# A change to a kernel

A Trainium2 kernel in raw Bass. Each change is traced through the code before it is run; then its result is given, and at the end why.

## The inputs

The reference program's inputs, by name, type and shape:

~~~text
x: float32 [8, 256, 512]
ctx_2048: float32 [8, 256, 512]
L0_xattn_Wh: float32 [4, 128, 128]
L0_xattn_wg_w: float32 [512, 512]
L0_xattn_wo_w: float32 [512, 512]
L0_xattn_gn_gamma: float32 [512]
L0_xattn_gn_beta: float32 [512]
L0_ffn_w1: float32 [1408, 512]
L0_ffn_w2: float32 [512, 1408]
L0_ffn_w3: float32 [1408, 512]
L1_xattn_Wi: float32 [1536, 16]
L1_xattn_bi: float32 [16]
L1_xattn_Wf: float32 [1536, 16]
L1_xattn_bf: float32 [16]
L1_xattn_ln_scale: float32 [512]
L1_ffn_norm_w: float32 [512]
L1_ffn_gate_w: float32 [32, 512]
L1_ffn_w13: float32 [32, 512, 512]
L1_ffn_w2: float32 [32, 256, 512]
L1_ffn_shared_gate_w: float32 [512, 256]
L1_ffn_shared_up_w: float32 [512, 256]
L1_ffn_shared_down_w: float32 [256, 512]
~~~

## The kernel

This version passes the check below. Parts that the changes do not touch are left out, as marked.

~~~python
from contextlib import ExitStack, contextmanager
import numpy as np
import concourse.bass as bass
from concourse import mybir
ALU = mybir.AluOpType
ACT = mybir.ActivationFunctionType
AX = mybir.AxisListType
F32 = mybir.dt.float32
F32R = mybir.dt.float32r
BF16 = mybir.dt.bfloat16
I32 = mybir.dt.int32
U32 = mybir.dt.uint32
ds = bass.ds
P = 128
B, S, D = 8, 256, 512
KD = D // P
CB = S // P
T = B * S
NT = T // P
LN_EPS = 1e-5
# ... lines 21 to 24 left out
KF = F0 // P
Q_EPS = 1e-5
ROUND = float(1.5 * 2 ** 23)
NH = 16
# ... lines 29 to 39 left out
class Steps:
    def __init__(self, eng, sem):
        self.eng, self.sem, self.n, self.base = eng, sem, 0, 0
# ... lines 43 to 45 left out
    def settle(self):
        self.eng.wait_ge(self.sem, self.base + self.n)
    def then(self, ins):
        self.did(ins)
        self.settle()
    @contextmanager
    def loop(self, lo, hi, per):
        before = self.n
        with self.eng.Fori(lo, hi) as i:
            self.base, self.n = (i - lo) * per + before, 0
            yield i
            assert self.n == per, f"{self.sem}: {self.n} steps in a round"
        self.base, self.n = 0, before + (hi - lo) * per
def shape_constants():
# ... lines 60 to 69 left out
    ident = np.eye(P, dtype=np.float32)
    future = np.where(r[:, None] <= r[None, :], 0.0, MASKED).astype(np.float32)
    before = (r[:, None] < r[None, :]).astype(np.float32)
# ... lines 73 to 78 left out
def program(nc, a, out, upto=99):
    with ExitStack() as top:
        held = [ExitStack(), []]
        def sem(name):
            held[1].append(held[0].enter_context(nc.semaphore(name)))
            return held[1][-1]
# ... lines 85 to 95 left out
        def scratch_dram(name, shape, dt=F32):
            return nc.dram_tensor(name, shape, dt, kind="Internal").ap()
        def psum(st, name, shape, dt=F32):
            return st.enter_context(nc.psum_tensor(name, shape, dt))
        def sbuf(st, name, shape, dt=F32):
            return st.enter_context(nc.sbuf_tensor(name, shape, dt))
        x = sbuf(top, "x_res", [P, NT, D])
        ident = sbuf(top, "ident", [P, P])
        powers = sbuf(top, "powers", [P, 2])
        x_rows = a["x"].rearrange("b (c p) d -> p (b c) d", p=P)
        y_d = [scratch_dram(f"y_d{s}", [T + P + NE, D]) for s in range(2)]
        ctx_rows = a["ctx_2048"].rearrange("b (c p) d -> p (b c) d", p=P)
        front = top.enter_context(ExitStack())
        early = (sbuf(front, "m_wraw", [P, 3 * KD, 2 * NH]), sbuf(front, "m_bias", [2 * NH, 1]),
                 sbuf(front, "ln_scale", [P, D]), sbuf(front, "future", [P, P]))
        kt_d = scratch_dram("kt_d", [B, P, KD * S])
        vc_d = scratch_dram("vc_d", [B, P, CB * D])
        with ExitStack() as st:
            tern = {n: sbuf(st, f"tern_{n}", [P, KF * D], BF16) for n in ("w1", "w3", "w2")}
            raw = sbuf(st, "raw", [P, KF * D])
            vt = sbuf(st, "v_rows", [P, NT, D])
# ... lines 117 to 125 stand in the diff
            rows = Rows(nc, front, sem, sbuf)
            with ExitStack() as st:
                mlstm(nc, st, sem, sbuf, psum, scratch_dram, a, x, ident, powers, early, tail, rows, kt_d, vc_d, upto)
        if upto >= 4:
            with ExitStack() as st:
                experts(nc, st, sem, sbuf, psum, scratch_dram, y_d, a, x, ident, powers, early[2], early[3], tail, rows, out)
# ... lines 132 to 139 left out
class Norm:
    def __init__(self, nc, st, sem, sbuf, name, lanes):
        self.nc = nc
        self.st6 = sbuf(st, f"{name}_st6", [P, lanes, 6])
        self.mv = sbuf(st, f"{name}_mv", [P, lanes, 2])
        self.ve = sbuf(st, f"{name}_ve", [P, lanes])
        self.rstd = sbuf(st, f"{name}_rstd", [P, lanes])
        self.var_ready = sem(f"{name}_var_ready")
        self.rstd_ready = sem(f"{name}_rstd_ready")
    def stats(self, steps, sources, eps):
        for c, src in enumerate(sources):
            steps.did(self.nc.vector.bn_stats(self.st6[:, c, :], src))
        steps.settle()
        self.nc.vector.tensor_copy(self.ve[:, 0:1], self.st6[:, 0, 0:1])
        for c in range(len(sources)):
            steps.did(self.nc.vector.bn_aggr(self.mv[:, c, :], self.st6[:, c, :]))
        steps.settle()
        self.nc.vector.tensor_scalar(self.ve[:, 0:len(sources)], self.mv[:, 0:len(sources), 1], eps, None,
                                     ALU.add).then_inc(self.var_ready, 1)
    def power(self, pool, powers, n, lanes):
        pool.wait_ge(self.var_ready, n)
        self.nc.gpsimd.tensor_tensor(self.rstd[:, 0:lanes], self.ve[:, 0:lanes],
                                     powers[:, 0:1].to_broadcast([P, lanes]), ALU.pow).then_inc(self.rstd_ready, 1)
class Turned:
    def __init__(self, sem, raw, vt):
        n = KF * D
# ... lines 166 to 175 stand in the diff
    rsum = sbuf(st, "rsum", [P, 3])
    wrec = sbuf(st, "wrec", [P, 3])
    raw_in = [sem(f"raw_in{j}") for j in range(3)]
    abs_done = sem("abs_done")
    pool_step = sem("r_pool_step")
    mean_ready = sem("mean_ready")
    names = ("w1", "w3", "w2")
    def load_raw(eng, j, dst):
        src = a[f"L0_ffn_{names[j]}"].rearrange("(j p) d -> p j d", p=P)
        eng.dma_start(dst[:].rearrange("p (j d) -> p j d", j=src.shape[1]), src).then_inc(raw_in[j], 16)
    def abs_sum(act, j, src):
        act.wait_ge(raw_in[j], 16)
        nc.scalar.activation(tern[names[j]][:], src[:], ACT.Abs, accum_out=rsum[:, j:j + 1]).then_inc(abs_done, 1)
    def mean(pool, steps, j):
        pool.wait_ge(abs_done, j + 1)
        m = w_mean[:, j:j + 1]
        steps.then(nc.gpsimd.partition_all_reduce(m, rsum[:, j:j + 1], P, bass.bass_isa.ReduceOp.add))
        steps.then(nc.gpsimd.tensor_scalar(m, m, 1.0 / (F0 * D), Q_EPS, ALU.mult, ALU.max))
        nc.gpsimd.tensor_tensor(wrec[:, j:j + 1], m, powers[:, 1:2], ALU.pow).then_inc(mean_ready, 1)
    def to_grid(steps, weights, start, n):
        cols = ds(start, n)
        for j, src in weights:
# ... lines 198 to 201 left out
        for j, src in weights:
# ... lines 203 to 206 left out
        for j, src in weights:
# ... lines 208 to 212 left out
    with ExitStack() as sa:
# ... lines 214 to 221 left out
        xn = sbuf(sa, "xn", [P, CB, D])
# ... lines 223 to 227 left out
        norm = Norm(nc, sa, sem, sbuf, "ln0", CB)
# ... lines 229 to 233 left out
        xn_ready, xt_ps, ct_ps, xt_sb, ct_sb = (sem(n) for n in ("xn_ready", "xt_ps", "ct_ps", "xt_sb", "ct_sb"))
# ... lines 235 to 239 left out
        def _(sp):
            sp.dma_start(x[:, 0:CB, :], x_rows[:, 0:CB, :]).then_inc(x_in[0], 16)
            sp.dma_start(ident[:], a["consts"][:, C_ID:C_ID + P]).then_inc(ident_in, 16)
            sp.dma_start(wh[:], a["L0_xattn_Wh"].rearrange("h d e -> d h e")).then_inc(wh_in, 16)
            sp.dma_start(cx[:, 0], ctx_rows[:, 0:CB, :]).then_inc(c_in[0], 16)
            sp.dma_start(wg[:], a["L0_xattn_wg_w"].rearrange("(k p) n -> p k n", p=P)).then_inc(wg_in, 16)
            sp.dma_start(x[:, CB:2 * CB, :], x_rows[:, CB:2 * CB, :]).then_inc(x_in[1], 16)
            sp.dma_start(cx[:, 1], ctx_rows[:, CB:2 * CB, :]).then_inc(c_in[1], 16)
# ... lines 248 to 256 left out
            with sp.Fori(0, B // 2 - 1) as i:
                for u in range(2):
                    at_b = 2 * CB * i + CB * (2 + u)
                    sp.wait_ge(x_in[u], 16 * i + 16)
                    sp.dma_start(x[:, ds(at_b, CB), :], x_rows[:, ds(at_b, CB), :]).then_inc(x_in[u], 16)
# ... lines 262 to 264 left out
                    sp.dma_start(cx[:, u], ctx_rows[:, ds(at_b, CB), :]).then_inc(c_in[u], 16)
# ... lines 266 to 273 left out
        def _(pool):
            steps = Steps(pool, pool_step)
            nc.gpsimd.memset(zeros[:], 0.0).then_inc(fill_done, 1)
            nc.gpsimd.memset(powers[:, 0:1], -0.5).then_inc(fill_done, 1)
            nc.gpsimd.memset(powers[:, 1:2], -1.0).then_inc(fill_done, 1)
# ... lines 279 to 287 left out
        def _(dve):
            steps = Steps(dve, dve_step)
            def normalise(b, i, u):
# ... lines 291 to 293 left out
                dve.wait_ge(norm.rstd_ready, b + 1)
                for c in range(CB):
                    nc.vector.tensor_scalar(xn[:, c, :], x[:, ds(CB * b + c, 1), :], norm.mv[:, c, 0:1],
                                            norm.rstd[:, c:c + 1], ALU.subtract, ALU.mult).then_inc(xn_ready, 1)
# ... lines 298 to 301 left out
            def centre(u):
# ... lines 303 to 305 left out
                nc.vector.tensor_tensor(heads, heads, vmean[:].unsqueeze(3).to_broadcast([P, CB, NH, DH]),
                                        ALU.subtract).then_inc(vc_ready, 1)
            def batch(b, u, nxt):
                dve.wait_ge(kt_out, 16 * b + 16)
                copies(b, ct_ps, None, (1, 3), lambda c: ct[:, :, c * P:(c + 1) * P], ct_sb)
                if nxt is not None:
                    normalise(b + 1, *nxt)
                for c in range(CB):
                    dve.wait_ge(v_ps, 2 * b + c + 1)
                    nc.vector.tensor_copy(vt[:, ds(CB * b + c, 1), :], ring[1 + c][:]).then_inc(v_sb, 1)
                centre(u)
# ... lines 317 to 321 left out
            dve.sem_inc(kt_out, 16)
# ... lines 323 to 338 left out
        def _(act):
            def batch(b):
                for c in range(CB):
                    act.wait_ge(xt_ps, 2 * b + c + 1)
                    nc.scalar.copy(xt[:, :, c * P:(c + 1) * P],
                                   ring[2 * c][:].rearrange("p (k n) -> p k n", n=P)).then_inc(xt_sb, 1)
                for c in range(CB):
                    act.wait_ge(q_ps, 2 * b + c + 1)
                    nc.scalar.copy(qt[:, :, c * P:(c + 1) * P],
                                   ring[(4, 0)[c]][:].rearrange("p (k n) -> p k n", n=P)).then_inc(q_sb, 1)
                for c in range(2):
                    act.wait_ge(w_ps, 2 * b + c + 1)
                    nc.scalar.activation(wt[:, 2 * c:2 * c + 2, ds(S * b, S)],
                                         ring[3 + c][:].rearrange("p (k n) -> p k n", n=S), ACT.Relu).then_inc(w_sb, 1)
# ... lines 353 to 358 left out
        def _(pe):
# ... lines 360 to 373 left out
            def turn(dst, src, done):
                for k in range(KD):
                    last = nc.tensor.transpose(dst[:, k * P:(k + 1) * P], src[:, k * P:(k + 1) * P], ident[:])
                last.then_inc(done, 1)
            def batch(b, i, u, first=False):
                for c in range(CB):
                    pe.wait_ge(xn_ready, 2 * b + c + 1)
# ... lines 381 to 420 left out
            with pe.Fori(1, B // 2) as i:
                batch(2 * i, i, 0)
                batch(2 * i + 1, i, 1)
    with ExitStack() as sb_:
# ... lines 425 to 430 left out
        o_bank = [psum(sb_, f"o_bank{c}", [P, D]) for c in range(CB)]
        y_bank = [psum(sb_, f"y_bank{c}", [P, D]) for c in range(CB)]
        p_bank = [psum(sb_, f"p_bank{c}", [P, D]) for c in range(CB)]
        m_bank = psum(sb_, "m_bank", [P, 2])
        norm = Norm(nc, sb_, sem, sbuf, "gn", CB)
        mean_ps, mean_sb, tern_ready = sem("mean_ps"), sem("mean_sb"), sem("tern_ready")
        wo_in, dve_step = sem("wo_in"), sem("gn_dve_step")
# ... lines 438 to 443 stand in the diff
            sp.dma_start(wo[:], a["L0_xattn_wo_w"].rearrange("(k p) n -> p k n", p=P)).then_inc(wo_in, 16)
            sp.dma_start(gam[:], a["L0_xattn_gn_gamma"].rearrange("(k p) -> p k", p=P),
                         allow_slow_non_contiguous=True).then_inc(wo_in, 16)
            sp.dma_start(bet[:], a["L0_xattn_gn_beta"].rearrange("(k p) -> p k", p=P),
                         allow_slow_non_contiguous=True).then_inc(wo_in, 16)
            load_raw(sp, 1, raw)
            load_raw(sp, 2, raw2)
            def turn_up(name, dst, done, j):
                sp.dma_start_transpose(dst[:, :, j * P:(j + 1) * P], tern[name][:, j * D:(j + 1) * D]).then_inc(done, 16)
            def turn_down(m):
                sp.dma_start_transpose(turned.w2t[:, :, m * P:(m + 1) * P],
                                       tern["w2"][:, m * F0:(m + 1) * F0]).then_inc(turned.w2_in, 16)
            sp.wait_ge(o_ps, CB * turned.first_batch_past[0])
            for j in range(KF):
                turn_up("w1", turned.w1t, turned.w1_in, j)
            sp.wait_ge(o_ps, CB * turned.first_batch_past[1])
            sp.wait_ge(tern_ready, 1)
            for j in range(KF // 2):
                turn_up("w3", turned.w3t, turned.w3_in, j)
# ... lines 463 to 481 stand in the diff
                    col = c * P
                    nc.tensor.matmul(o_bank[c][:, h * P:(h + 1) * P], at[:, h * S + col:h * S + col + P],
                                     vt[:, ds(CB * b, 1), h * P:(h + 1) * P], start=True, stop=False)
                    second = ones[:] if c == 0 else at[:, H0 * S + h * P:H0 * S + (h + 1) * P]
                    last = nc.tensor.matmul(o_bank[c][:, h * P:(h + 1) * P], second,
                                            vt[:, ds(CB * b + 1, 1), h * P:(h + 1) * P], start=False, stop=True)
                last.then_inc(o_ps, 1)
        @block.tensor
        def _(pe):
            def batch(b, first=False, final=False, with_means=False):
                for c in range(CB):
# ... lines 493 to 495 left out
                    for k in range(KD):
                        last = nc.tensor.transpose(y_bank[c][:, k * P:(k + 1) * P], y[:, c, k * P:(k + 1) * P], ident[:])
# ... lines 498 to 503 left out
                for c in range(CB):
                    pe.wait_ge(z_ready, 2 * b + c + 1)
                    if not first:
                        pe.wait_ge(x_added, 2 * b + c - 1)
# ... lines 508 to 516 left out
            batch(QUIET, with_means=True)
            with pe.Fori(QUIET + 1, B - 1) as b:
                batch(b)
            batch(B - 1, final=True)
        @block.scalar
        def _(act):
            def batch(b):
                for c in range(CB):
                    act.wait_ge(y_ps, 2 * b + c + 1)
                    for k in range(KD):
                        last = nc.scalar.activation(zt[:, c, k * P:(k + 1) * P], y_bank[c][:, k * P:(k + 1) * P],
                                                    ACT.Identity, bias=bet[:, k:k + 1], scale=gam[:, k:k + 1])
                    last.then_inc(y_scaled, 1)
            act.wait_ge(wo_in, 48)
            batch(0)
            def rest(lo, hi):
# ... lines 533 to 542 stand in the diff
            def normalise(b, between=None):
                dve.wait_ge(o_ps, 2 * b + CB)
                norm.stats(steps, [o_bank[c][:] for c in range(CB)], GN_EPS)
                if between:
                    between()
                dve.wait_ge(norm.rstd_ready, b + 1)
                for c in range(CB):
                    nc.vector.tensor_scalar(y[:, c, :], o_bank[c][:], norm.mv[:, c, 0:1], norm.rstd[:, c:c + 1],
                                            ALU.subtract, ALU.mult).then_inc(y_ready, 1)
            def gate(b):
                for c in range(CB):
                    dve.wait_ge(y_scaled, 2 * b + c + 1)
                    z = zt[:, c, :].rearrange("p (k n) -> p k n", n=P)
                    nc.vector.tensor_tensor(z, z, wt[:, :, ds(S * b + c * P, P)], ALU.mult).then_inc(z_ready, 1)
            def residual(b, c):
                dve.wait_ge(p_ps, 2 * b + c + 1)
                nc.vector.tensor_tensor(x[:, ds(CB * b + c, 1), :], x[:, ds(CB * b + c, 1), :], p_bank[c][:],
                                        ALU.add).then_inc(x_added, 1)
# ... lines 561 to 563 left out
            def ternary_piece(n):
# ... lines 565 to 567 left out
                nc.vector.tensor_scalar(tern[names[j]][:, cols], src[:, cols], -1.0, None, ALU.max).then_inc(tern_ready, 1)
            def means():
                dve.wait_ge(mean_ps, 1)
                nc.vector.tensor_scalar(w_mean[:, 1:3], m_bank[:], 1.0 / (F0 * D), Q_EPS, ALU.mult,
                                        ALU.max).then_inc(mean_sb, 1)
            def batch(b, piece=None):
                gate(b)
                if piece:
                    normalise(b + 1, between=lambda: ternary_piece(piece - 1))
                else:
                    normalise(b + 1)
                if piece == 0:
                    means()
                residual(b, 0)
                if piece is not None:
                    if piece == 0:
                        dve.wait_ge(mean_ready, 2)
                    to_grid(steps, *piece_of(piece))
                residual(b, 1)
# ... lines 587 to 609 stand in the diff
    hqt = sbuf(st, "f_hqt", [P, 2, KF, P], BF16)
    hbig = sbuf(st, "f_hbig", [P, 1])
    hscl = sbuf(st, "f_hscl", [P, 1])
    hdeq = sbuf(st, "f_hdeq", [P, 2])
    hd2 = sbuf(st, "f_hd2", [P, 2])
# ... lines 615 to 637 stand in the diff
        with eng(0, NT // 2 - 4) as i:
            for u in range(2):
                middle(2 * i + 4 + u, u, i + 2)
        for t in range(NT - 4, NT):
            last(t, t % 2, t // 2)
    @block.sync
    def _(sp):
        wraw, bias, lns, future = early
        for k, n in enumerate(("Wi", "Wf")):
            sp.dma_start(wraw[:, :, k * NH:(k + 1) * NH],
                         a["L1_xattn_" + n].rearrange("(k p) n -> p k n", p=P)).then_inc(early_in, 16)
        for k, n in enumerate(("bi", "bf")):
            sp.dma_start(bias[k * NH:(k + 1) * NH, :],
                         a["L1_xattn_" + n].rearrange("(p o) -> p o", o=1)).then_inc(early_in, 16)
# ... lines 652 to 661 stand in the diff
            sp.dma_start_transpose(hqt[:, par], hq[:, par]).then_inc(hqt_in[par], 16)
# ... lines 663 to 714 stand in the diff
    def _(pe):
        def up(par, bank, wgt, done):
            for n in range(3):
                lo, hi = 512 * n, min(512 * n + 512, F0)
                for k in range(KD):
                    last = nc.tensor.matmul(bank[:, n, 0:hi - lo], xqt[:, par, k, :], wgt[:, k, lo:hi],
                                            start=k == 0, stop=k == KD - 1)
            last.then_inc(done, 1)
        def down(t, par, m):
            pe.wait_ge(hqt_in[par], 16 * m + 16)
            after(pe, x_added, t - 1)
            for k in range(KF):
                last = nc.tensor.matmul(o_bank[par][:], hqt[:, par, k, :], w2t[:, k, :], start=k == 0, stop=k == KF - 1)
            last.then_inc(o_ps, 1)
        def tile(t, par, m):
            inner = not isinstance(t, int)
            first = not inner and t == 0
            pe.wait_ge(xqt_in[par], 16 * m + 16)
            after(pe, sil_ready, t)
            if first:
                pe.wait_ge(turned.w1_in, 16 * turned.turns["w1"])
            up(par, g_bank, w1t, g_ps)
            after(pe, u_used, t)
            if first:
                pe.wait_ge(turned.w3_in, 16 * turned.turns["w3"])
            up(par, u_bank, w3t, u_ps)
            if inner or t >= 2:
                if not inner and t == 2:
                    pe.wait_ge(turned.w2_in, 16 * turned.turns["w2"])
                down(t - 2, par, m - 1)
        tiles(pe.Fori, tile, tile, tile)
        for t in range(NT - 2, NT):
# ... lines 747 to 761 stand in the diff
        def silu(t, par):
            act.wait_ge(g_ps, t + 1)
            act.wait_ge(d_ready, t + 1)
            after(act, u_used, t)
            nc.scalar.activation(sil[:], g_bank[:].rearrange("p n f -> p (n f)")[:, 0:F0], ACT.Silu,
                                 scale=d13[:, par, 0:1]).then_inc(sil_ready, 1)
# ... lines 768 to 803 stand in the diff
            after(dve, hq_ready, t)
            nc.vector.scalar_tensor_tensor(hid[:], u_bank[:].rearrange("p n f -> p (n f)")[:, 0:F0],
# ... lines 806 to 812 stand in the diff
            integers(hq[:, par], hid, hq_ready)
        def residual(t, par):
            dve.wait_ge(hd_ready, t + 1)
            dve.wait_ge(o_ps, t + 1)
            row = x[:, ds(t, 1), :]
            nc.vector.scalar_tensor_tensor(row, o_bank[par][:], hd2[:, par:par + 1], row, ALU.mult, ALU.add).then_inc(x_added, 1)
# ... lines 819 to 837 stand in the diff
        residual(NT - 1, 1)
class Tail:
    W = DH + 1
    def __init__(self, st, sbuf):
        n = CB * NH
        self.all = sbuf(st, "tail", [P, 4096])
        at = [0]
        def take(size):
            at[0] += size
            return self.all[:, at[0] - size:at[0]]
        heads = lambda v: v.rearrange("p (c h e) -> p c h e", c=CB, h=NH)
        columns = lambda v: v.rearrange("p (c h) -> p c h", c=CB)
        self.raw, self.h, self.sq = heads(take(n * self.W)), heads(take(n * DH)), heads(take(n * DH))
        self.nrm, self.nrm2, self.var, self.rs, self.floor = (columns(take(n)) for _ in range(5))
        self.last_h = self.sq
        self.last_nrm, self.last_nrm2, self.last_var, self.last_rs = (columns(take(n)) for _ in range(4))
        self.gw = take(D)[0:NE]
class Rows:
    def __init__(self, nc, st, sem, sbuf):
        self.both = sbuf(st, "e_rows", [P, 4 * CB * D])
        self.xl, self.r = (self.both[:, 2 * CB * D * j:2 * CB * D * (j + 1)].rearrange("p (u c d) -> p u c d", u=2, c=CB)
                           for j in range(2))
        self.nw = sbuf(st, "norm_w", [P, D])
        self.nc = nc
        self.inverse = sbuf(st, "e_inverse", [P, CB])
        self.me, self.rr = (sbuf(st, "e_" + n, [P, 2, CB]) for n in ("me", "rr"))
        self.norm = Norm(nc, st, sem, sbuf, "ln3", CB)
        self.e_in, self.xl_ready, self.me_ready, self.rr_ready, self.r_ready = (
            sem("e_" + n) for n in ("in", "xl_ready", "me_ready", "rr_ready", "r_ready"))
    def stats(self, dve, steps, b, sources):
        self.norm.stats(steps, sources, LN_EPS)
        dve.wait_ge(self.norm.var_ready, b + 1)
        steps.then(self.nc.vector.reciprocal(self.inverse[:], self.norm.ve[:]))
        for c in range(CB):
            last = self.nc.vector.tensor_scalar(self.me[:, b % 2, c:c + 1], self.inverse[:, c:c + 1], self.norm.mv[:, c, 1:2], M_EPS,
                                                ALU.mult, ALU.add)
        last.then_inc(self.me_ready, 1)
# ... lines 875 to 879 left out
def mlstm(nc, st, sem, sbuf, psum, scratch_dram, a, x, ident, powers, early, tail, rows, kt_d, vc_d, upto):
# ... lines 881 to 886 left out
    wraw, bias, lns, future = early
    g_t = sbuf(st, "g_t", [P, CB, BH])
    xn = sbuf(st, "m_xn", [P, CB, D])
# ... lines 890 to 892 left out
    norms = [Norm(nc, st, sem, sbuf, f"ln2{u}", CB) for u in range(2)]
# ... lines 894 to 899 left out
    warm = sbuf(st, "h_warm", [P, 1])
# ... lines 901 to 914 left out
    w_sum, a_step, g_step, xn_ready, xt_ps, xt_sb, g_ps, g_sb = (
        sem("m_" + n) for n in ("w_sum", "a_step", "g_step", "xn_ready", "xt_ps", "xt_sb", "g_ps", "g_sb"))
# ... lines 917 to 925 left out
    spread = sem("h_spread")
    (fills, dve_step, g_staged, v_staged, masked, d_ready, qk_ps, c_ready, pv_ps, h_sb, h_read, scaled,
     sq_ready, var_ready, rs_ready, factor_ready, pool_step) = (
        sem("h_" + n) for n in ("fills", "dve_step", "g_staged", "v_staged", "masked", "d_ready", "qk_ps",
# ... lines 930 to 935 left out
    def after(eng, semaphore, value):
        if not isinstance(value, int) or value > 0:
            eng.wait_ge(semaphore, value)
# ... lines 939 to 947 left out
    def _(sp):
        def keys(b):
            sp.dma_start(ak[:, b % 2].rearrange("p k n -> p (k n)"),
                         kt_d[b:b + 1].rearrange("b p n -> p (b n)")).then_inc(kt_in[b % 2], 16)
# ... lines 952 to 962 left out
        def values(b, u):
            sp.dma_start(cx[:, u].rearrange("p c d -> p (c d)"),
                         vc_d[ds(b, 1)].rearrange("b p n -> p (b n)")).then_inc(v_ld[u], 16)
# ... lines 966 to 972 left out
        def scores(b, u):
            sp.dma_start(qt[:, u].rearrange("p k n -> p (k n)"),
                         qt_d[ds(b, 1)].rearrange("b p n -> p (b n)")).then_inc(qk_ld[u], 16)
            sp.dma_start(kt[:, u].rearrange("p k n -> p (k n)"),
                         kt_d[ds(b, 1)].rearrange("b p n -> p (b n)")).then_inc(qk_ld[u], 16)
        keys(0)
        keys(1)
        for b in range(B - 1):
            store_q(b)
            if b + 2 < B:
                sp.wait_ge(g_ps, b + 1)
# ... lines 984 to 993 left out
        sp.sem_inc(rows_ld[0][0], 16)
# ... lines 995 to 1002 left out
        with sp.Fori(0, B // 2 - 1) as i:
            for u in range(2):
# ... lines 1005 to 1007 left out
                sp.wait_ge(d_ready, NG * done + NG)
# ... lines 1009 to 1015 left out
    def _(pool):
        for b in range(B):
            norms[b % 2].power(pool, powers, b // 2 + 1, CB)
        steps = Steps(pool, pool_step)
# ... lines 1020 to 1025 left out
        def finish(b, u):
            weigh(b, u)
            pool.wait_ge(var_ready, OPEN + b + 1)
            nc.gpsimd.tensor_tensor(rs.rearrange("p c h -> p (c h)"), var.rearrange("p c h -> p (c h)"),
                                    powers[:, 0:1].to_broadcast([P, CB * NH]), ALU.pow).then_inc(rs_ready, 1)
# ... lines 1031 to 1037 left out
        for opened in (rs_ready, factor_ready, scaled):
            pool.sem_inc(opened, OPEN)
# ... lines 1040 to 1048 left out
    def _(act):
        steps = Steps(act, soft_step)
# ... lines 1051 to 1099 left out
        def batch(b, m, u, first=False, final=False):
# ... lines 1101 to 1137 left out
    def _(pe):
        def turn(b):
            u = b % 2
            for c in range(CB):
                pe.wait_ge(xn_ready, 2 * b + c + 1)
                if b >= 2:
                    pe.wait_ge(xt_sb, 2 * (b - 2) + c + 1)
                for k in range(KD):
                    last = nc.tensor.transpose(qk[:, 2 * u + c, k * P:(k + 1) * P], xn[:, c, k * P:(k + 1) * P], ident[:])
                last.then_inc(xt_ps, 1)
# ... lines 1148 to 1201 left out
        def batch(b, m, u, first=False):
            pe.wait_ge(qk_ld[u], 32 * m + 32)
            for k in range(NG):
                scores(b, k, u)
                if first and k == 1:
                    pe.wait_ge(g_sb, B)
                if k:
                    values(b, k - 1, u)
                elif not first:
                    values(b - 1, NG - 1, 1 - u)
            if first:
                turn_gates(1)
                turn_floors()
# ... lines 1215 to 1226 left out
    def _(dve):
        gate_steps = Steps(dve, g_step)
        def moments(b):
            norms[b % 2].stats(a_steps, [x[:, CB * b + c, :] for c in range(CB)], LN_EPS)
        def normalise(b):
            norm = norms[b % 2]
# ... lines 1233 to 1253 left out
        steps = Steps(dve, dve_step)
# ... lines 1255 to 1285 left out
        def scale(b):
# ... lines 1287 to 1305 left out
        def batch(b, m, u, first=False, final=False):
# ... lines 1307 to 1351 left out
def experts(nc, st, sem, sbuf, psum, scratch_dram, y_d, a, x, ident, powers, lns, count_row, tail, rows, out):
# ... lines 1353 to 1382 left out
    with ExitStack() as sr:
        logits = sbuf(sr, "logits", [P, NT, NE])
        xl, r, nw, rr, norm = rows.xl, rows.r, rows.nw, rows.rr, rows.norm
# ... lines 1386 to 1442 left out
        spare = sbuf(sr, "rt_spare", [P, 1])
# ... lines 1444 to 1462 left out
        gwt_ps, gwt_sb, r_ps, rt_sb, l_ps, l_sb, g_ps, u_ps, sil_ready, av_ready, d_ps, added = (
# ... lines 1464 to 1565 left out
        def _(act):
            def turned(b):
# ... lines 1568 to 1577 left out
            def hot(t):
# ... lines 1579 to 1583 left out
                nc.scalar.activation(ohs[:, q, :, 1, :], ohhi[:, t % HI_DEEP], ACT.Copy,
                                     scale=float(t - NT)).then_inc(hot_ready, 1)
# ... lines 1586 to 1614 left out
        def _(pe):
# ... lines 1616 to 1621 left out
            def turn(b):
                pe.wait_ge(r_ready, b + 1)
                if b:
                    pe.wait_ge(rt_sb, b)
                for c in range(CB):
                    for k in range(KD):
                        last = nc.tensor.transpose(tbank[c][:, k * P:(k + 1) * P], r[:, b % 2, c, k * P:(k + 1) * P], ident[:])
                last.then_inc(r_ps, 1)
# ... lines 1630 to 1736 left out
        def _(dve):
# ... lines 1738 to 1756 left out
            def moments(b):
                rows.stats(dve, steps, b, [x[:, CB * b + c, :] for c in range(CB)])
            def normal(b):
                dve.wait_ge(norm.rstd_ready, b + 1)
                if b >= 2:
                    dve.wait_ge(xl_out[b % 2], 16 * (b // 2))
                for c in range(CB):
                    last = nc.vector.tensor_scalar(xl[:, b % 2, c, :], x[:, CB * b + c, :], norm.mv[:, c, 0:1],
                                                   norm.rstd[:, c:c + 1], ALU.subtract, ALU.mult)
                last.then_inc(xl_ready, 1)
# ... lines 1767 to 1970 left out
    with ExitStack() as se:
        SPLIT = 4
# ... lines 1973 to 2086 left out
        def _(pe):
            def turn(n, q, s):
                pe.wait_ge(got[q][s], 16 * n + 16)
                for k in range(KD):
                    last = nc.tensor.transpose(xbank[s][:, k * P:(k + 1) * P], xg[q][s][:, k * P:(k + 1) * P], ident[:])
                last.then_inc(xt_ps, 1)
# ... lines 2093 to 2128 left out
            def rest(n, q, e, following=None):
                i = 2 * n + q
                turn_act(i, 0)
                if following:
                    turn(n + q, 1 - q, 0)
                    turn(n + q, 1 - q, 1)
                down(i, 0, e[0], between=lambda: turn_act(i, 1))
                down(i, 1, e[1])
                if following:
                    for s in range(2):
                        up(i + 1, s, following[s])
# ... lines 2140 to 2190 left out
        def _(act):
            def turned(i, q, s, first=False):
# ... lines 2193 to 2244 left out
        def _(dve):
            def lo_part(dst, src, hi):
                return nc.vector.tensor_tensor(dst, src, hi.bitcast(F32), ALU.subtract)
            def turned(i, s):
# ... lines 2249 to 2256 left out
            def split_13(e):
                at, raw = ds(e % SPLIT, 1), ds(e % 2, 1)
# ... lines 2259 to 2261 left out
            def split_2(e):
                at, raw = ds(e % SPLIT, 1), ds(e % 2, 1)
# ... lines 2264 to 2384 left out
~~~

## The check

Each version is built for the chip and then run in the instruction-level simulator with its race detector on. The run must end, and the outputs must be finite and agree with the reference within bounds. A version can fail by a data race, a semaphore race, a deadlock, NaN or inf, wrong values, a read of memory that it has not written, or a refusal by the build. The simulator fills memory that was never written with NaN and refuses most reads of bytes that still belong to an earlier tile.

## Change 1, to the kernel above

~~~diff
--- before.py
+++ after.py
@@ -117,9 +117,10 @@
             w_mean = sbuf(st, "w_mean", [P, 3])
             turned = Turned(sem, raw, vt)
             with ExitStack() as sr:
-                retention(nc, sr, sem, sbuf, psum, a, x, x_rows, ctx_rows, ident, powers, tern, w_mean, raw, vt, turned, kt_d, vc_d, upto)
+                ffn = retention(nc, sr, st, sem, sbuf, psum, a, x, x_rows, ctx_rows, ident, powers, tern, w_mean, raw, vt, turned,
+                                kt_d, vc_d, upto)
             if upto >= 2:
-                bit_ffn(nc, st, sem, sbuf, psum, a, x, ident, powers, turned, w_mean, early)
+                bit_ffn(nc, st, sem, sbuf, psum, a, x, ident, powers, turned, w_mean, early, ffn)
         clear_semaphores()
         if upto >= 3:
             tail = Tail(front, sbuf)
@@ -166,10 +167,77 @@
         dead = vt[:].rearrange("p t d -> p (t d)").bitcast(BF16)
         self.w1t, self.w3t = (dead[:, n * j:n * (j + 1)].rearrange("p (k f) -> p k f", k=KD) for j in range(2))
         self.w2t = raw[:].bitcast(BF16)[:, 0:n].rearrange("p (f d) -> p f d", f=KF)
+        self.spare = dead[:, 2 * n:]
         self.first_batch_past = [-(-n * (j + 1) // (2 * CB * D)) for j in range(2)]
         self.w1_in, self.w3_in, self.w2_in = (sem(f"{n}_turned_in") for n in ("w1", "w3", "w2"))
         self.turns = {"w1": KF, "w3": KF, "w2": KD}
-def retention(nc, st, sem, sbuf, psum, a, x, x_rows, ctx_rows, ident, powers, tern, w_mean, raw, vt, turned, kt_d, vc_d, upto):
+class FfnRows:
+    def __init__(self, nc, st, sem, sbuf, x, powers, w_mean, turned):
+        self.nc, self.x, self.powers, self.w_mean = nc, x, powers, w_mean
+        high = lambda name, shape, dt=F32: st.enter_context(nc.sbuf_tensor(name, shape, dt, side="right"))
+        self.xn = [high(f"f_xn{u}", [P, D]) for u in range(2)]
+        self.xq = high("f_xq", [P, 2, D], BF16)
+        self.xqt = turned.spare[:, 0:2 * KD * P].rearrange("p (u k n) -> p u k n", u=2, k=KD)
+        self.big, self.scl, self.nmr, self.nmean, self.minus, self.round_up, self.warm = (
+            high("f_" + n, [P, 1]) for n in ("big", "scl", "nmr", "nmean", "minus", "round", "warm"))
+        self.deq, self.d13 = high("f_deq", [P, 2]), high("f_d13", [P, 2, 2])
+        self.norm = Norm(nc, st, sem, lambda s, *v: high(*v), "ln1", 1)
+        (self.round_ready, self.nmean_ready, self.nmr_ready, self.xn_ready, self.xs_ready, self.xa_ready, self.d_ready,
+         self.xq_ready, self.u_ps, self.u_used, self.tick) = (
+            sem("f_" + n) for n in ("round_ready", "nmean_ready", "nmr_ready", "xn_ready", "xs_ready", "xa_ready", "d_ready",
+                                    "xq_ready", "u_ps", "u_used", "tick"))
+        self.xqt_in = [sem(f"f_xqt_in{u}") for u in range(2)]
+    def constants(self, pool):
+        self.nc.gpsimd.memset(self.round_up[:], ROUND).then_inc(self.round_ready, 1)
+        self.nc.gpsimd.memset(self.minus[:], -1.0).then_inc(self.round_ready, 1)
+        pool.wait_ge(self.round_ready, 2)
+    def moments(self, dve, steps, t):
+        after(dve, self.xn_ready, t)
+        self.norm.stats(steps, [self.x[:, ds(t, 1), :]], LN_EPS)
+    def column(self, pool, t):
+        self.norm.power(pool, self.powers, t + 1, 1)
+        after(pool, self.xn_ready, t)
+        self.nc.gpsimd.tensor_tensor(self.nmean[:], self.norm.mv[:, 0, 0:1], self.minus[:], ALU.mult).then_inc(self.nmean_ready, 1)
+        pool.wait_ge(self.norm.rstd_ready, t + 1)
+        pool.wait_ge(self.nmean_ready, t + 1)
+        self.nc.gpsimd.tensor_tensor(self.nmr[:], self.nmean[:], self.norm.rstd[:, 0:1], ALU.mult).then_inc(self.nmr_ready, 1)
+    def normal(self, act, t, par):
+        act.wait_ge(self.nmr_ready, t + 1)
+        after(act, self.xq_ready, t - 1)
+        self.nc.scalar.activation(self.xn[par][:], self.x[:, ds(t, 1), :].rearrange("p o d -> p (o d)"), ACT.Identity,
+                                  bias=self.nmr[:], scale=self.norm.rstd[:, 0:1]).then_inc(self.xn_ready, 1)
+    def spread(self, dve, steps, t, par):
+        dve.wait_ge(self.xn_ready, t + 1)
+        after(dve, self.d_ready, t - 1)
+        after(dve, self.xa_ready, t)
+        spread(self.nc, steps, self.xn[par], self.big, self.deq[:, par:par + 1], self.scl, self.xs_ready)
+    def grid(self, act, t, par):
+        act.wait_ge(self.xs_ready, t + 1)
+        act.wait_ge(self.xn_ready, t + 1)
+        self.nc.scalar.activation(self.xn[par][:], self.xn[par][:], ACT.Identity, bias=self.round_up[:],
+                                  scale=self.scl[:]).then_inc(self.xa_ready, 1)
+    def integers(self, pool, t, par, m):
+        pool.wait_ge(self.xa_ready, t + 1)
+        after(pool, self.xqt_in[par], 16 * m)
+        pool.sem_inc(self.tick, 1)
+        self.nc.gpsimd.tensor_scalar(self.xq[:, par], self.xn[par][:], ROUND, 127.0, ALU.subtract, ALU.min).then_inc(self.xq_ready, 1)
+    def scales(self, pool, t, par):
+        pool.wait_ge(self.xs_ready, t + 1)
+        after(pool, self.u_used, t - 1)
+        self.nc.gpsimd.tensor_tensor(self.d13[:, par], self.deq[:, par:par + 1].to_broadcast([P, 2]), self.w_mean[:, 0:2],
+                                     ALU.mult).then_inc(self.d_ready, 1)
+    def turn(self, sp, t, par):
+        sp.wait_ge(self.xq_ready, t + 1)
+        after(sp, self.u_ps, t - 1)
+        sp.dma_start_transpose(self.xqt[:, par], self.xq[:, par]).then_inc(self.xqt_in[par], 16)
+def after(eng, semaphore, value):
+    if not isinstance(value, int) or value > 0:
+        eng.wait_ge(semaphore, value)
+def spread(nc, steps, src, bigs, step, scale, ready):
+    steps.then(nc.vector.tensor_reduce(bigs[:], src[:], AX.X, ALU.max, apply_absolute_value=True))
+    steps.then(nc.vector.tensor_scalar(step, bigs[:], Q_EPS, 1.0 / 127.0, ALU.max, ALU.mult))
+    nc.vector.reciprocal(scale[:], step).then_inc(ready, 1)
+def retention(nc, st, keep, sem, sbuf, psum, a, x, x_rows, ctx_rows, ident, powers, tern, w_mean, raw, vt, turned, kt_d, vc_d, upto):
     wt = sbuf(st, "gate_t", [P, KD, T])
     at = sbuf(st, "a_t", [P, H0 * (S + P)])
     ones = sbuf(st, "ones", [P, P])
@@ -438,6 +506,7 @@
         o_ps, y_ready, y_ps, y_scaled, z_ready, p_ps, x_added = (
             sem(n) for n in ("o_ps", "y_ready", "y_ps", "y_scaled", "z_ready", "p_ps", "x_added"))
         QUIET = 3
+        ffn = FfnRows(nc, keep, sem, sbuf, x, powers, w_mean, turned)
         block = sb_.enter_context(nc.Block())
         @block.sync
         def _(sp):
@@ -463,19 +532,33 @@
             sp.wait_ge(tern_ready, 2)
             for j in range(KF // 2, KF):
                 turn_up("w3", turned.w3t, turned.w3_in, j)
+            sp.wait_ge(o_ps, CB * B)
+            for t in range(2):
+                ffn.turn(sp, t, t)
             for half in range(2):
                 sp.wait_ge(tern_ready, 3 + half)
                 for m in range(KD // 2 * half, KD // 2 * (half + 1)):
                     turn_down(m)
         @block.gpsimd
         def _(pool):
-            with pool.Fori(0, QUIET + 2) as b:
+            ffn.constants(pool)
+            for b in range(2):
+                norm.power(pool, powers, b + 1, CB)
+            for t in range(2):
+                ffn.column(pool, t)
+            norm.power(pool, powers, 3, CB)
+            ffn.column(pool, 2)
+            for b in range(3, QUIET + 2):
                 norm.power(pool, powers, b + 1, CB)
             pool.wait_ge(mean_sb, 1)
             nc.gpsimd.tensor_tensor(wrec[:, 1:3], w_mean[:, 1:3], powers[:, 1:2].to_broadcast([P, 2]),
                                     ALU.pow).then_inc(mean_ready, 1)
-            with pool.Fori(QUIET + 2, B) as b:
+            ffn.integers(pool, 0, 0, 0)
+            for b in range(QUIET + 2, B):
                 norm.power(pool, powers, b + 1, CB)
+                if b == QUIET + 2:
+                    ffn.integers(pool, 1, 1, 0)
+            ffn.scales(pool, 0, 0)
         def pv(b):
             for c in range(CB):
                 for h in range(H0):
@@ -533,10 +616,17 @@
                 with act.Fori(lo, hi) as b:
                     act.wait_ge(p_ps, 2 * b)
                     batch(b)
-            rest(1, QUIET)
+            rest(1, 2)
+            act.wait_ge(ffn.round_ready, 2)
+            for t in range(2):
+                ffn.normal(act, t, t)
+            rest(2, QUIET)
+            for t in range(2):
+                ffn.grid(act, t, t)
             abs_sum(act, 1, raw)
             abs_sum(act, 2, raw2)
             rest(QUIET, B)
+            nc.scalar.activation(ffn.warm[:], ffn.minus[:], ACT.Silu)
         @block.vector
         def _(dve):
             steps = Steps(dve, dve_step)
@@ -587,23 +677,26 @@
                 if piece is not None:
                     off_grid(steps, *piece_of(piece))
             normalise(0)
-            with steps.loop(0, QUIET, 4) as b:
-                batch(b)
+            batch(0)
+            dve.wait_ge(x_added, CB)
+            for t in range(2):
+                ffn.moments(dve, steps, t)
+            batch(1)
+            for t in range(2):
+                ffn.spread(dve, steps, t, t)
+            dve.wait_ge(x_added, CB + 1)
+            ffn.moments(dve, steps, 2)
+            batch(2)
             for b in range(QUIET, B - 1):
                 batch(b, piece=b - QUIET)
             gate(B - 1)
             ternary_piece(B - 2 - QUIET)
             for c in range(CB):
                 residual(B - 1, c)
-def bit_ffn(nc, st, sem, sbuf, psum, a, x, ident, powers, turned, w_mean, early):
+    return ffn
+def bit_ffn(nc, st, sem, sbuf, psum, a, x, ident, powers, turned, w_mean, early, ffn):
     w1t, w3t, w2t = turned.w1t, turned.w3t, turned.w2t
-    xn = [sbuf(st, f"f_xn{u}", [P, D]) for u in range(2)]
-    big = sbuf(st, "f_big", [P, 1])
-    deq = sbuf(st, "f_deq", [P, 2])
-    scl = sbuf(st, "f_scl", [P, 1])
-    d13 = sbuf(st, "f_d13", [P, 2, 2])
-    xq = sbuf(st, "f_xq", [P, 2, D], BF16)
-    xqt = sbuf(st, "f_xqt", [P, 2, KD, P], BF16)
+    d13, xqt, round_up = ffn.d13, ffn.xqt, ffn.round_up
     sil = sbuf(st, "f_silu", [P, F0])
     hid = sbuf(st, "f_hid", [P, F0])
     hq = sbuf(st, "f_hq", [P, 2, F0], BF16)
@@ -615,23 +708,13 @@
     g_bank = psum(st, "g_bank", [P, 3, 512])
     u_bank = psum(st, "u_bank", [P, 3, 512])
     o_bank = [psum(st, f"f_o_bank{u}", [P, D]) for u in range(2)]
-    nmr = sbuf(st, "f_nmr", [P, 1])
-    nmean = sbuf(st, "f_nmean", [P, 1])
-    minus = sbuf(st, "f_minus", [P, 1])
-    round_up = sbuf(st, "f_round", [P, 1])
-    norm = Norm(nc, st, sem, sbuf, "ln1", 1)
     dve_step = sem("f_dve_step")
     early_in = sem("f_early_in")
-    (round_ready, nmean_ready, nmr_ready, xn_ready, xs_ready, xa_ready, d_ready, xq_ready, g_ps, u_ps, sil_ready, u_used,
-     hs_ready, ha_ready, hd_ready, hq_ready, o_ps, x_added, pool_tick) = (
-        sem("f_" + n) for n in ("round_ready", "nmean_ready", "nmr_ready", "xn_ready", "xs_ready", "xa_ready", "d_ready", "xq_ready",
-                                "g_ps", "u_ps", "sil_ready", "u_used", "hs_ready", "ha_ready", "hd_ready",
-                                "hq_ready", "o_ps", "x_added", "pool_tick"))
-    xqt_in, hqt_in = ([sem(f"f_{n}_in{u}") for u in range(2)] for n in ("xqt", "hqt"))
+    d_ready, u_ps, u_used, xqt_in = ffn.d_ready, ffn.u_ps, ffn.u_used, ffn.xqt_in
+    g_ps, sil_ready, hs_ready, ha_ready, hd_ready, hq_ready, o_ps, x_added = (
+        sem("f_" + n) for n in ("g_ps", "sil_ready", "hs_ready", "ha_ready", "hd_ready", "hq_ready", "o_ps", "x_added"))
+    hqt_in = [sem(f"f_hqt_in{u}") for u in range(2)]
     block = st.enter_context(nc.Block())
-    def after(eng, semaphore, value):
-        if not isinstance(value, int) or value > 0:
-            eng.wait_ge(semaphore, value)
     def tiles(eng, first, middle, last):
         for t in range(4):
             first(t, t % 2, t // 2)
@@ -652,10 +735,6 @@
         sp.dma_start(lns[:], a["L1_xattn_ln_scale"].rearrange("(o d) -> o d", o=1).partition_broadcast(P)
                      .rearrange("p o d -> p (o d)")).then_inc(early_in, 16)
         sp.dma_start(future[:], a["consts"][:, C_FUT:C_FUT + P]).then_inc(early_in, 16)
-        def turn_x(t, par):
-            sp.wait_ge(xq_ready, t + 1)
-            after(sp, u_ps, t - 1)
-            sp.dma_start_transpose(xqt[:, par], xq[:, par]).then_inc(xqt_in[par], 16)
         def turn_h(t, par):
             sp.wait_ge(hq_ready, t + 1)
             after(sp, o_ps, t - 1)
@@ -663,52 +742,25 @@
         for t in range(NT + 1):
             if t:
                 turn_h(t - 1, (t - 1) % 2)
-            for ahead in range(3) if t == 0 else (t + 2,):
-                if ahead < NT:
-                    turn_x(ahead, ahead % 2)
+            if t + 2 < NT:
+                ffn.turn(sp, t + 2, t % 2)
         sp.wait_ge(early_in, 96)
     @block.gpsimd
     def _(pool):
-        nc.gpsimd.memset(round_up[:], ROUND).then_inc(round_ready, 1)
-        nc.gpsimd.memset(minus[:], -1.0).then_inc(round_ready, 1)
-        pool.wait_ge(round_ready, 2)
-        def scales(t, par):
-            pool.wait_ge(xs_ready, t + 1)
-            after(pool, u_used, t - 1)
-            nc.gpsimd.tensor_tensor(d13[:, par], deq[:, par:par + 1].to_broadcast([P, 2]), w_mean[:, 0:2],
-                                    ALU.mult).then_inc(d_ready, 1)
-        def moments(t):
-            norm.power(pool, powers, t + 1, 1)
-            after(pool, xn_ready, t)
-            nc.gpsimd.tensor_tensor(nmean[:], norm.mv[:, 0, 0:1], minus[:], ALU.mult).then_inc(nmean_ready, 1)
-            pool.wait_ge(norm.rstd_ready, t + 1)
-            pool.wait_ge(nmean_ready, t + 1)
-            nc.gpsimd.tensor_tensor(nmr[:], nmean[:], norm.rstd[:, 0:1], ALU.mult).then_inc(nmr_ready, 1)
         def hidden_scale(t, par):
             pool.wait_ge(hs_ready, t + 1)
             after(pool, x_added, t - 1)
             nc.gpsimd.tensor_tensor(hd2[:, par:par + 1], hdeq[:, par:par + 1], w_mean[:, 2:3], ALU.mult).then_inc(hd_ready, 1)
-        def integers_x(t, par, m):
-            pool.wait_ge(xa_ready, t + 1)
-            after(pool, xqt_in[par], 16 * m)
-            pool.sem_inc(pool_tick, 1)
-            nc.gpsimd.tensor_scalar(xq[:, par], xn[par][:], ROUND, 127.0, ALU.subtract, ALU.min).then_inc(xq_ready, 1)
         def tile(t, par, m):
             inner = not isinstance(t, int)
             if inner or t + 1 < NT:
-                scales(t + 1, 1 - par)
+                ffn.scales(pool, t + 1, 1 - par)
             if inner or t:
                 hidden_scale(t - 1, 1 - par)
             if inner or t + 3 < NT:
-                moments(t + 3)
+                ffn.column(pool, t + 3)
             if inner or t + 2 < NT:
-                integers_x(t + 2, par, m + 1)
-        moments(0)
-        moments(1)
-        integers_x(0, 0, 0)
-        scales(0, 0)
-        integers_x(1, 1, 0)
-        moments(2)
+                ffn.integers(pool, t + 2, par, m + 1)
         tiles(pool.Fori, tile, tile, tile)
         hidden_scale(NT - 1, 1)
     @block.tensor
@@ -747,15 +799,6 @@
             down(t, t % 2, t // 2)
     @block.scalar
     def _(act):
-        def normal(t, par):
-            act.wait_ge(nmr_ready, t + 1)
-            after(act, xq_ready, t - 1)
-            nc.scalar.activation(xn[par][:], x[:, ds(t, 1), :].rearrange("p o d -> p (o d)"), ACT.Identity,
-                                 bias=nmr[:], scale=norm.rstd[:, 0:1]).then_inc(xn_ready, 1)
-        def grid_x(t, par):
-            act.wait_ge(xs_ready, t + 1)
-            act.wait_ge(xn_ready, t + 1)
-            nc.scalar.activation(xn[par][:], xn[par][:], ACT.Identity, bias=round_up[:], scale=scl[:]).then_inc(xa_ready, 1)
         def grid_h(t):
             act.wait_ge(hs_ready, t + 1)
             nc.scalar.activation(hid[:], hid[:], ACT.Identity, bias=round_up[:], scale=hscl[:]).then_inc(ha_ready, 1)
@@ -768,36 +811,19 @@
         def tile(t, par, m):
             inner = not isinstance(t, int)
             if inner or t + 2 < NT:
-                normal(t + 2, par)
+                ffn.normal(act, t + 2, par)
             silu(t, par)
             if inner or t:
                 grid_h(t - 1)
             if inner or t + 2 < NT:
-                grid_x(t + 2, par)
-        act.wait_ge(round_ready, 2)
-        normal(0, 0)
-        normal(1, 1)
-        grid_x(0, 0)
-        grid_x(1, 1)
+                ffn.grid(act, t + 2, par)
         tiles(act.Fori, tile, tile, tile)
         grid_h(NT - 1)
     @block.vector
     def _(dve):
         steps = Steps(dve, dve_step)
-        def spread(src, bigs, step, scale, ready):
-            steps.then(nc.vector.tensor_reduce(bigs[:], src[:], AX.X, ALU.max, apply_absolute_value=True))
-            steps.then(nc.vector.tensor_scalar(step, bigs[:], Q_EPS, 1.0 / 127.0, ALU.max, ALU.mult))
-            nc.vector.reciprocal(scale[:], step).then_inc(ready, 1)
         def integers(dst, src, done):
             nc.vector.tensor_scalar(dst, src[:], ROUND, 127.0, ALU.subtract, ALU.min).then_inc(done, 1)
-        def moments(t):
-            after(dve, xn_ready, t)
-            norm.stats(steps, [x[:, ds(t, 1), :]], LN_EPS)
-        def spread_x(t, par):
-            dve.wait_ge(xn_ready, t + 1)
-            after(dve, d_ready, t - 1)
-            after(dve, xa_ready, t)
-            spread(xn[par], big, deq[:, par:par + 1], scl, xs_ready)
         def hidden(t, par):
             dve.wait_ge(u_ps, t + 1)
             dve.wait_ge(sil_ready, t + 1)
@@ -806,7 +832,7 @@
                                            d13[:, par, 1:2], sil[:], ALU.mult, ALU.mult).then_inc(u_used, 1)
             dve.wait_ge(u_used, t + 1)
             after(dve, hd_ready, t - 1)
-            spread(hid, hbig, hdeq[:, par:par + 1], hscl, hs_ready)
+            spread(nc, steps, hid, hbig, hdeq[:, par:par + 1], hscl, hs_ready)
         def integers_h(t, par, m):
             dve.wait_ge(ha_ready, t + 1)
             after(dve, hqt_in[par], 16 * m)
@@ -819,19 +845,14 @@
         def tile(t, par, m):
             inner = not isinstance(t, int)
             if inner or t + 2 < NT:
-                spread_x(t + 2, par)
+                ffn.spread(dve, steps, t + 2, par)
             if inner or t + 3 < NT:
-                moments(t + 3)
+                ffn.moments(dve, steps, t + 3)
             if inner or t:
                 integers_h(t - 1, 1 - par, m - 1 + par)
             hidden(t, par)
             if inner or t >= 2:
                 residual(t - 2, par)
-        moments(0)
-        moments(1)
-        spread_x(0, 0)
-        spread_x(1, 1)
-        moments(2)
         tiles(lambda lo, hi: steps.loop(lo, hi, 12), tile, tile, tile)
         integers_h(NT - 1, 1, NT // 2 - 1)
         residual(NT - 2, 0)
~~~

### Trace

1. Hunks in diff order.
- `program`: `retention` gains the outer stack `st` and returns `ffn`; `bit_ffn` receives it.
- `Turned`: `self.spare = dead[:, 2 * n:]`, the end of `vt` seen as bf16.
- `FfnRows`: holds the `f_` row buffers, the semaphores and the methods that `bit_ffn` had. Its buffers take `side="right"`, and `xqt` moves into `spare`. `after` and `spread` become module functions.
- Second retention block, SP: turns 0 and 1 go between the `w3` and `w2` turns.
- Pool: `Fori` loops unrolled, with columns 0 to 2, integers 0 and 1, and scales 0 interleaved.
- ACT: `rest(1, QUIET)` is split around two normals and followed by two grids; a `Silu` is added at the end.
- DVE: three batches unrolled, with moments 0 to 2 and spreads 0 and 1.
- `bit_ffn`: the same prologue items are removed, and names are taken from `ffn`.

2. Does every name still resolve? `bit_ffn` takes `d13`, `xqt`, `round_up`, `d_ready`, `u_ps`, `u_used` and `xqt_in` from `ffn`, and creates the eight remaining semaphores plus `hqt_in`. The method `spread` calls the module `spread`, since a method name is not in scope inside its body. `mlstm` has a local `spread` semaphore and a local `after`, which shadow only there. `Norm` calls `sbuf(st, name, shape)`, and the lambda drops the stack and calls `high(name, shape)`. All resolve.

3. Can `xqt` overwrite live `vt`? `vt` is 16*512 fp32, or 16384 bf16 per partition. `w1t` and `w3t` take 2n = 1024*KF of them. The line defining F0 is left out; three 512-wide slices hold it, so KF is at most 12 and `spare` has at least 4096 elements against 2*4*128 = 1024. The bytes belong to a late batch of `vt`. `sp.wait_ge(o_ps, CB * B)` is 16. `pv` adds one per c, two per batch, so 16 means that batch 7's last matmul has completed; the Trainium skill's TensorE page says that matmuls complete in program order. The region is no longer read when the transpose lands. Its start lies a multiple of 2048 bytes into `vt`, and the destination is SBUF with 2-byte elements, so these conditions on the transpose operands hold.

4. DVE, ACT and Pool for rows 0 and 1. DVE: batch 0 gives `x_added` = 2, then `dve.wait_ge(x_added, CB)`, then moments 0. Moments 1 waits `xn_ready` >= 1, from `normal(0)`, which ACT reaches only after its batch 1. That batch needs `p_ps` 2 (gate 0, already issued) and `y_ps` 3 and 4, from `y_ready` 3 and 4 of `normalise(1)`, inside DVE's batch 0. That needs `rstd_ready` 2, and Pool does powers 1 and 2 before column 0. No printed wait closes a cycle; the PE waits in the omitted lines cannot be checked.

5. Could Pool overwrite `rstd` while ACT reads it for row 0? `power` is called before `after(pool, self.xn_ready, t)`. Its `var_ready` 2 comes from moments 1, however, which DVE starts only after `xn_ready` 1, so `normal(0)` has finished. `mv`, `ve`, `nmean` and `nmr` follow the same chain. Within a column, `rstd_ready` and `nmean_ready` are both waited on before the product.

6. Then DVE batch 1: gate 1, and `normalise(2)` needing `rstd_ready` 3. Pool issues power 3 after column 1, whose inputs (`var_ready` 2, `xn_ready` 1) exist by then. Spread 0 needs `xn_ready` 1. Spread 1 needs `xa_ready` 1 from `grid(0)`, after ACT's `rest(2, QUIET)`. ACT batch 2 wants `p_ps` 4 (gate 1 done; `x_added` 1 and 2 done) and `y_ps` 5 and 6, from `normalise(2)`, already past. `grid(0)` then waits `xs_ready` 1, set by spread 0. The cycle suspected here is not present.

7. Moments 2 reads x tile 2, which is batch 1, c = 0. `dve.wait_ge(x_added, CB + 1)` is 3, exactly `residual(1, 0)`. `xn_ready` 2 protects the statistics. Column 2 sits after power 3 on Pool and before power 4; power 4 is wanted by `normalise(3)` in DVE batch 2, issued after moments 2. Consistent.

8. Pool's middle part: powers 4 and 5 precede `pool.wait_ge(mean_sb, 1)`. `means()` runs in DVE batch 3 after `normalise(4)`, which needs `rstd_ready` 5: supplied. Integers 0 needs `xa_ready` 1, and ACT's grids come before `abs_sum`, so it is met. Power 6 precedes integers 1. Scales 0 reads `w_mean[:, 0:2]`: column 1 is behind `mean_sb`, column 0 was settled by Pool's own `steps.then` in the first block. `deq` is behind `xs_ready` 1.

9. SP waits for `xq_ready` 1 and 2 before the `w2` turns. Integers 0 and 1 depend on raw loads that SP issued earlier and on no later SP item. `after(sp, u_ps, t - 1)` emits nothing for t = 0 and 1. All transposes here are on the SP queue, so the DMA page's warning about two transposing streams is not met.

10. Handover to `bit_ffn`. Tile 0: `normal(2)` needs `nmr_ready` 3 (column 2 done) and `xq_ready` 1. Spread 2 needs `d_ready` 1 (scales 0) and `xa_ready` 2. Scales 1 runs in Pool's tile 0. Integers 2 waits `xqt_in[0]` >= 16, set by the early turn 0. SP at t = 0 issues turn 2, at t = 13 turn 15; at t = 14 none. Parity `t % 2` equals that of t + 2. Deleted `act.wait_ge(round_ready, 2)`: ACT waited for it in the earlier block. The middle loop still counts 12 DVE steps: spread 2, moments 2, hidden's spread 2 account for the changed calls with the same counts as before.

11. `Silu` on `ffn.minus` writes `warm`, which nothing reads; `minus` is behind `round_ready` 2. The row buffers enter `keep`, outlive `sr`, and are allocated after `sa` has closed.

12. Space: the extra is xn 4096 + xq 2048 + scalars 28 + deq 8 + d13 16 + norm 40 = 6236 bytes per partition beside `wt`, `tern`, `raw`, `vt` and x. The allocations of `raw2`, `wo`, `y` and F0 stand in omitted lines, so the total cannot be formed. The `side` argument is likewise not shown elsewhere; no printed line refuses it.

13. Weighing: no printed line yields a race, a hang or an unwritten read. The riskiest new access is the transpose into `vt`'s end, closed by `sp.wait_ge(o_ps, CB * B)`. The residual doubt is SBUF space in the second retention block. The forecast is a pass.

Verdict before the run: it passes the check (chance of passing: 80 in 100).

### Result

The version passed the check. It also gave the right result on a Trainium2 chip.

## Why change 1 passed

A near version failed with a data race:

~~~text
RaceCondition: Single-core race (core 0)
READ(x_res) without proper synchronization with prior op WRITE(x_res) which is DVE instruction #150, but this READ is only synchronized with DVE instructions through #147.
Prior Instruction I-1389 : DVE TensorTensor wait:S[p_ps]>=1 out=[dt.float32@x_res_set:[[8192, 128], [1, 512]]] in=[dt.float32@x_res_set:[[8192, 128], [1, 512]], dt.float32@p_bank0_set:[[512, 128], [1, 512]]] op=AluOpType.add  update:S[x_added]++1
Current Instruction I-1392 : DVE BNStats out=[dt.float32@ln1_st6_set:[[6, 128], [1, 6]]] in=[dt.float32@x_res_set:[[8192, 128], [1, 512]]]  update:S[gn_dve_step]++1
~~~

From that version to this one:

~~~diff
--- before.py
+++ after.py
@@ -679,4 +679,5 @@
             normalise(0)
             batch(0)
+            dve.wait_ge(x_added, CB)
             for t in range(2):
                 ffn.moments(dve, steps, t)
@@ -684,4 +685,5 @@
             for t in range(2):
                 ffn.spread(dve, steps, t, t)
+            dve.wait_ge(x_added, CB + 1)
             ffn.moments(dve, steps, 2)
             batch(2)
~~~

The likeliest break is a same-engine read after write on `x`. `residual` writes a row tile on DVE with `.then_inc(x_added, 1)`. Now `ffn.moments` reads that tile on DVE inside the same block, through `bn_stats`. `dve.wait_ge(x_added, CB)` holds moments 0 and 1 until both residuals of batch 0 have completed. `dve.wait_ge(x_added, CB + 1)`, which is 3, holds moments 2 until `residual(1, 0)` has.

The near version differs by exactly these two waits. Its message names `residual(0, 0)` (`wait:S[p_ps]>=1`, `S[x_added]++1`, DVE #150) and a BNStats into `ln1_st6`, which is `moments(0)`; that read was synchronized only through #147. The second wait has no message of its own, and the run does not show that it is needed: spreads 0 and 1 stand between `residual(1, 0)` and moments 2, and their `steps.then` calls wait on DVE instructions later than that write, which may already cover it.

The rule is in the message and in the Trainium skill's VectorE page: the DRAIN does not make a same-engine read after write safe. That page also says one intervening DVE op removed the staleness it measured, and `residual(0, 1)` stands between the named pair, so harm on the chip is unclear (not run).

In the kernel before the change, moments stood in `bit_ffn`'s own `nc.Block()`, after the block with the residuals; that boundary likely ordered them.

The trace in hindsight. Step 4 decides the fault in the message, and step 7 treats the second wait: step 4 quotes `dve.wait_ge(x_added, CB)` with `x_added` = 2, and step 7 ties 3 to `residual(1, 0)`. Neither states that DVE order alone would not suffice, and step 13 ranks a different access as the riskiest, so the real risk is closed by numbers but not named.

Recounted and right: 6236 bytes, 12 steps per loop round (6 per tile, two tiles).

Step 3's F0, step 4's PE waits, step 8's settled mean of column 0 (its call is not printed) and step 12's space total rest on left-out lines. The pass settles the space and `side` doubts and shows no deadlock or race in the simulator; the chip gave the right result.

To carry over. When a read is moved into the block where the same VectorE queue writes those bytes, check that it is synchronized with VectorE instructions through that write, for example by a wait on the write's own completion semaphore, at a count that covers the tile read, or on that of a later VectorE instruction, or by an explicit drain between.
